# A change to a kernel

A Trainium2 kernel in raw Bass. Each change is traced through the code before it is run; then its result is given, and at the end why.

## The inputs

From the reference program:

~~~python
kernel_name = 'mk_xattn_ffn_d1_seqx_r8_5beb38'
~~~

The reference program's inputs, by name, type and shape:

~~~text
x: float32 [4, 256, 512]
ctx_1024: float32 [4, 64, 128]
mask_SxS2_ff0: float32 [256, 64]
L0_ffn_w1: float32 [1792, 512]
L0_ffn_w1_scale: float32 [14, 4]
L0_ffn_w3: float32 [1792, 512]
L0_ffn_w3_scale: float32 [14, 4]
L0_ffn_w2: float32 [512, 1792]
L0_ffn_w2_scale: float32 [4, 14]
~~~

## The kernel

This version passes the check below. Parts that the changes do not touch are left out, as marked.

~~~python
from contextlib import ExitStack
import numpy as np
import concourse.bass as bass
from concourse import mybir
F32 = mybir.dt.float32
F32R = mybir.dt.float32r
ALU = mybir.AluOpType
ACT = mybir.ActivationFunctionType
AX = mybir.AxisListType
P = 128
B, S, T, D, INTER = 4, 256, 64, 512, 1792
OCTS = D // P
GROUPS = 8
HALVES = T // 32
TB = S // 32
BLOCK = 2 * S
TILE = 128
CHUNKS = INTER // P
STEPS = B * CHUNKS
SLOTS = 3 * CHUNKS
EPS = 1e-5
SCALE = 0.25
RING = 9
# ... lines 24 to 26 left out
ATTS = 4
def chunk_of(n):
    return n % CHUNKS if n // CHUNKS % 2 == 0 else CHUNKS - 1 - n % CHUNKS
def plan_loads():
    loads, of_step, held = [], [], {}
    for n in range(STEPS):
        c = chunk_of(n)
        if c not in held:
            if len(held) < RING:
                slot, free = len(held), None
            else:
                after = [chunk_of(m) for m in range(n, STEPS)]
                last = {k: max(m for m in range(n) if chunk_of(m) == k) for k in held}
                out = max(held, key=lambda k: (after.index(k) if k in after else STEPS, -last[k]))
                slot, free = loads[held.pop(out)][1], last[out]
            held[c] = len(loads)
            loads.append((c, slot, free))
# ... lines 44 to 50 stand in the diff
    for m in range(EARLY, 3 * CHUNKS):
        at.setdefault((m - EARLY) * (SLOTS - 4) // (3 * CHUNKS - EARLY), []).append(divmod(m, 3))
    for k in range(CHUNKS, len(LOADS)):
        p, j = 1 + (k - CHUNKS) // LATER, (k - CHUNKS) % LATER
        for kind in range(3):
            at.setdefault(SLOTS * p + 3 * (3 + 2 * j) + 2 * kind, []).append((k, kind))
    return at
# ... lines 58 to 62 left out
SCORE = {at: q for q, at in OCTET_AT.items()}
SHIFT = {at + 3: q for q, at in OCTET_AT.items()}
VALUE = {at + 5: q for q, at in OCTET_AT.items()}
NORM_AT = {(1, 0): (0, 4), (1, 1): (32, 37), (2, 0): (34, 40), (2, 1): (SLOTS + 30, SLOTS + 35),
           (3, 0): (SLOTS + 32, SLOTS + 38), (3, 1): (2 * SLOTS + 30, 2 * SLOTS + 35)}
TURN = {turn: norm for norm, (turn, back) in NORM_AT.items()}
BACK = {back: norm for norm, (turn, back) in NORM_AT.items()}
def build(nc, xq, xr, kd, vd, mask, sel, scales, w1, w3, w2, out):
    with ExitStack() as ctx:
        def sb(name, shape, dt=F32):
            return ctx.enter_context(nc.sbuf_tensor(name, shape, dt))
        def sem(name):
            return ctx.enter_context(nc.semaphore(name))
        xs = sb("xs", [P, OCTS, B * S])
        kt = sb("kt", [P, B, GROUPS * HALVES, 32])
        vp = sb("vp", [P, B, OCTS, 32])
        mask_split = sb("mask_split", [P, S], F32R)
# ... lines 80 to 86 stand in the diff
        norms = 4 * B
        stat6 = sb("stat6", [P, norms, 6])
        mv = sb("mv", [P, norms, 2])
        ve = sb("ve", [P, norms])
        root = sb("root", [P, norms])
        newton = sb("newton", [P, norms, 2])
        rstd = sb("rstd", [P, norms])
        x_tok = sb("x_tok", [P, 2, D])
        xn = sb("xn", [P, OCTS, S])
        xn_hi = sb("xn_hi", [P, 2, OCTS, S], F32R)
        xn_lo = sb("xn_lo", [P, 2, OCTS, S], F32R)
        max2 = sb("max2", [P, 2, 32])
        maxs = sb("maxs", [P, 3, 32])
        max_rows = sb("max_rows", [P, 2, S], F32R)
        tops = sb("tops", [P, 2, 4, 4, 8])
        e = sb("e", [P, 3, 4, S])
# ... lines 103 to 118 stand in the diff
        zeros = h[:, :, :].rearrange("p k s -> p (k s)").bitcast(mybir.dt.bfloat16)[:, 0:BLOCK]
        h_hi = sb("h_hi", [P, H_BUFS, S], F32R)
        h_lo = sb("h_lo", [P, H_BUFS, S], F32R)
        s_ps = ctx.enter_context(nc.psum_tensor("s_ps", [P, 4, BLOCK], F32))
        f_ps = ctx.enter_context(nc.psum_tensor("f_ps", [P, 4, BLOCK], F32))
        y_ps, g_ps, u_ps = f_ps[:, 0:2, :], f_ps[:, 2, :], f_ps[:, 3, :]
        in_ident = sem("in_ident")
        in_sel = sem("in_sel")
        in_mask = sem("in_mask")
        in_scl = sem("in_scl")
        in_x = [sem(f"in_x{k}") for k in range(2 * B)]
        in_k = [sem(f"in_k{k}") for k in range(B)]
        in_v = [sem(f"in_v{k}") for k in range(B)]
        in_w = [[sem(f"in_w{kind}_{k}") for k in range(RAW)] for kind in range(3)]
        out_done = sem("out_done")
        const_pool = sem("const_pool")
        ident_done = sem("ident_done")
        const_act = sem("const_act")
        pick_done = sem("pick_done")
        sel_done = sem("sel_done")
        mask_done = sem("mask_done")
        scl_done = sem("scl_done")
        dve_link = sem("dve_link")
# ... lines 142 to 147 stand in the diff
        xn_done = sem("xn_done")
        xn_hi_done = sem("xn_hi_done")
        xn_lo_done = sem("xn_lo_done")
# ... lines 151 to 160 stand in the diff
        e_done = sem("e_done")
        v_done = sem("v_done")
        a_done = sem("a_done")
        r_done = sem("r_done")
# ... lines 165 to 170 left out
        th_done = sem("th_done")
        tg_done = sem("tg_done")
        h_done = sem("h_done")
        h_hi_done = sem("h_hi_done")
# ... lines 175 to 182 stand in the diff
            return s_ps[:, 2 + j, :] if which == 0 or b == 0 else s_ps[:, j, :]
        def tokens(b, j):
            return slice(b * S + j * TILE, b * S + (j + 1) * TILE)
        line = GROUPS * HALVES * P
        def key_rows(b, r):
            at = kd.offset + b * P * line + r * (16 * line + 32)
            return bass.AP(kd.tensor, at, [[64 * line, 2], [line, 16], [P, GROUPS * HALVES], [1, 32]])
# ... lines 190 to 193 left out
        def _(sp):
            def load_x(b):
                for j in range(2):
                    sp.dma_start(xs[:, :, tokens(b, j)], xr[b, :, :, j * TILE:(j + 1) * TILE]).then_inc(in_x[2 * b + j], 16)
            def load_keys(b):
                for r in range(4):
                    sp.dma_start(kt[32 * r:32 * r + 32, b, :, :], key_rows(b, r)).then_inc(in_k[b], 16)
            def load_values(b):
                sp.dma_start(vp[:, b, :, :], value_rows(b)).then_inc(in_v[b], 16)
            def load_weights(k):
                for kind in range(3):
                    if k >= RAW:
                        sp.wait_ge(w_lo_done[kind], k - RAW + 1)
                    sp.dma_start(w_raw[:, kind, k % RAW, :, :], [w1, w3, w2][kind][LOADS[k][0], :, :, :])\
                      .then_inc(in_w[kind][k % RAW], 16)
            def store(b):
                for half in range(2):
                    sp.wait_ge(y_taken, 2 * b + half + 1)
                    sp.dma_start(out[b // 2, :, 2 * half:2 * half + 2, b % 2 * S:b % 2 * S + S],
# ... lines 213 to 220 stand in the diff
            load_weights(1)
            load_x(1)
            load_keys(1)
            load_values(1)
# ... lines 225 to 234 left out
            sp.wait_ge(out_done, 16 * 2 * B)
        @block.tensor
        def _(pe):
            def warm(count):
                for _ in range(count):
                    pe.matmul(s_ps[:, 0, :], zeros[:, 0:P], zeros[:, :], start=True, stop=True)
            def turn(b, which, j):
                if which == 0:
                    pe.wait_ge(in_x[2 * b + j], 16)
                    if b >= 2:
                        pe.wait_ge(a_done, OCTS * b)
                else:
                    pe.wait_ge(r_done, OCTS * (b + 1))
                dst = t_bank(b, which, j)
                for o in range(OCTS):
                    last = pe.transpose(dst[:, o * P:(o + 1) * P], xs[:, o, tokens(b, j)], ident[:, :])
                last.then_inc(x_turned, 1)
            def back(b, which, j):
                k = nt(b, which, j)
                pe.wait_ge(ln_norm, k + 1)
                dst = t_bank(b, which, j)
                for o in range(OCTS):
                    last = pe.transpose(dst[:, o * P:(o + 1) * P], x_tok[:, k % 2, o * P:(o + 1) * P], ident[:, :])
                last.then_inc(x_back, 1)
            select = sel_p[:, :, :, :].rearrange("p w h t -> p (w h t)")
            def keys(b, o, r):
                return kt[32 * r:32 * r + 32, b, 4 * o:4 * o + 4, :].rearrange("p x t -> p (x t)")
            def token_masks(j, banks):
                for dst in banks:
                    pe.matmul(dst.rearrange("p (o x) -> p o x", o=OCTS), mask_split[:, j * TILE:(j + 1) * TILE],
                              select.unsqueeze(1).broadcast_to([P, OCTS, P]), start=True, stop=False, skip_group_check=True)
            def token_scores(j):
                pe.wait_ge(xn_done, j + 1)
                banks = [s_ps, f_ps][j]
                for o in range(OCTS):
                    for r in range(4):
# ... lines 271 to 312 stand in the diff
                    pe.wait_ge(xn_done, 2 * (b + 1))
                    pe.wait_ge(in_k[b], 16 * 4)
                for r in range(4):
                    if r == 3:
                        pe.wait_ge(a_done, q)
                    pe.matmul(s_ps[:, r, 0:S], select, mask_split[:, :], start=True, stop=False, skip_group_check=True)
                for r in range(4):
                    last = pe.matmul(s_ps[:, r, 0:S], keys(b, o, r), xn[32 * r:32 * r + 32, o, :], start=False, stop=False,
                                     skip_group_check=True)
                last.then_inc(s_done, 1)
            def shift(q):
                pe.wait_ge(m_done, q - OCTS + 1)
                if q == OCTS:
                    pe.wait_ge(sel_done, 2)
                for r in range(4):
                    last = pe.matmul(s_ps[:, r, 0:S], rowsel[:, r, :, :].rearrange("p w t -> p (w t)"), max_rows[:, q % 2, :],
                                     start=False, stop=True, skip_group_check=True)
                last.then_inc(sh_done, 1)
            def values(q):
# ... lines 332 to 339 stand in the diff
                    last = pe.matmul(dst[32 * r:32 * r + 32, S:2 * S], ones_p[:, :, :].rearrange("p w d -> p (w d)"),
                                     e[:, q % 3, r, :], start=True, stop=True)
                last.then_inc(v_done, 1)
            def attention(slot):
                if slot in VALUE:
                    values(VALUE[slot])
# ... lines 346 to 349 left out
                for j in range(2):
                    if slot in TURN:
                        turn(*TURN[slot], j)
                    if slot in BACK:
                        back(*BACK[slot], j)
            def hidden_half(n, kind):
# ... lines 356 to 360 left out
                if n == 0:
                    pe.wait_ge(a_done, OCTS)
# ... lines 363 to 366 left out
                dst = [g_ps, u_ps][kind][:, 0:S]
                for o in range(OCTS):
                    pe.matmul(dst, w_hi[:, ring, kind, o, :], xn_hi[:, b % 2, o, :], start=(o == 0), stop=False)
                    pe.matmul(dst, w_lo[:, ring, kind, o, :], xn_hi[:, b % 2, o, :], start=False, stop=False)
                    last = pe.matmul(dst, w_hi[:, ring, kind, o, :], xn_lo[:, b % 2, o, :], start=False, stop=(o == OCTS - 1))
                last.then_inc([g_done, u_done][kind], 1)
            def output_step(n):
# ... lines 374 to 382 left out
                for o in range(OCTS):
                    y = y_ps[:, o // 2, o % 2 * S:(o % 2 + 1) * S]
                    fresh = n % CHUNKS == 0 and o % 2 == 0
                    pe.matmul(y, w_hi[:, ring, 2, o, :], hi, start=fresh, stop=False, skip_group_check=True)
                    pe.matmul(y, w_hi[:, ring, 2, o, :], lo, start=False, stop=False, skip_group_check=True)
                    last = pe.matmul(y, w_lo[:, ring, 2, o, :], hi, start=False, stop=(n % CHUNKS == CHUNKS - 1),
                                     skip_group_check=True)
                    if o % 2 == 1:
                        last.then_inc(y_done, 1)
            def step(n):
# ... lines 393 to 396 left out
                if n < STEPS - CHUNKS:
                    attention(3 * n + 1)
                if n >= LAG:
                    output_step(n - LAG)
# ... lines 401 to 443 stand in the diff
                output_step(n)
        @block.vector
        def _(dve):
            links = [0]
            def after(ins):
                links[0] += 1
                ins.then_inc(dve_link, 1)
                return links[0]
            def link(ins):
                dve.wait_ge(dve_link, after(ins))
            def statistics(b, which, j):
# ... lines 455 to 461 stand in the diff
                dve.wait_ge(ln_rstd, k + 1)
                if k >= 2:
                    dve.wait_ge(x_back, k - 1)
                dve.tensor_scalar(x_tok[:, k % 2, :], t_bank(b, which, j), mv[:, k, 0:1], rstd[:, k:k + 1],
                                  ALU.subtract, ALU.mult).then_inc(ln_norm, 1)
            def low_half(b, j):
                dve.wait_ge(xn_hi_done, 2 * b + j + 1)
                at = (slice(None), b % 2, slice(None), slice(j * TILE, (j + 1) * TILE))
                dve.tensor_tensor(xn_lo[at], t_bank(b, 1, j).rearrange("p (o t) -> p o t", o=OCTS), xn_hi[at].bitcast(F32),
# ... lines 471 to 484 stand in the diff
                                       s_ps[:, :, 0:S].rearrange("p x (a c) -> p x a c", c=32), AX.X, ALU.max, apply_transpose=True))
                after(dve.tensor_reduce(max2[0:32, 1, :], max2[32:64, 0, :].unsqueeze(2), AX.X, ALU.max))
                link(dve.tensor_reduce(max2[64:96, 1, :], max2[96:128, 0, :].unsqueeze(2), AX.X, ALU.max))
                both = max2[:, :, :].rearrange("p k x -> p x k")
                after(dve.tensor_reduce(maxs[:, 0, :], both, AX.X, ALU.max))
                link(dve.tensor_reduce(maxs[:, 1, :].bitcast(F32R), both, AX.X, ALU.max, negate=True))
                with nc.allow_low_precision(reason="the low half of the maximum, after its rounded high half"):
                    link(dve.tensor_reduce(maxs[:, 2, :].bitcast(F32R), maxs[:, 0:2, :].rearrange("p k x -> p x k"), AX.X, ALU.add,
                                           negate=True))
                dve.wait_ge(a_done, q)
                parts = maxs[:, 1:3, :].rearrange("p k x -> p x k").unsqueeze(3)
                link(dve.transpose(rows[:, :].rearrange("p (x k c) -> p x k c", k=2, c=4), parts.broadcast_to([P, 32, 2, 4])))
                dve.wait_ge(sh_done, q - 1)
# ... lines 498 to 514 stand in the diff
                dve.scalar_tensor_tensor(out=tg[:, :], in0=th[:, :], scalar=1.0, in1=g_ps[:, 0:S], op0=ALU.add,
                                         op1=ALU.mult).then_inc(tg_done, 1)
            def hidden(n):
                dve.wait_ge(u_done, n + 1)
# ... lines 519 to 521 left out
                dve.tensor_tensor(h[:, n % 2, :], tg[:, :], u_ps[:, 0:S], ALU.mult).then_inc(h_done, 1)
            def output(b):
                dve.wait_ge(r_done, OCTS * (b + 1))
                for half in range(2):
                    dve.wait_ge(y_done, 2 * CHUNKS * b + 2 * (CHUNKS - 1) + half + 1)
                    stream = xs[:, 2 * half:2 * half + 2, b * S:(b + 1) * S]
                    dve.tensor_tensor(stream, y_ps[:, half, :].rearrange("p (o t) -> p o t", o=2), stream,
                                      ALU.add).then_inc(y_taken, 1)
            def round_weights(k, kind):
                c, slot, free = LOADS[k]
                dve.wait_ge(wd_done[kind], OCTS * (k + 1))
                if free is not None:
                    dve.wait_ge([g_done, u_done, y_done][kind], [1, 1, 2][kind] * (free + 1))
                dve.tensor_reduce(w_hi[:, slot, kind, :, :], w_raw[:, kind, k % RAW, :, :].unsqueeze(3), AX.X,
                                  ALU.max).then_inc(w_hi_done[kind], 1)
            def attention(slot):
                if slot - 1 in VALUE:
                    weigh(VALUE[slot - 1])
# ... lines 540 to 548 left out
            def step(n):
                for third in range(3):
# ... lines 551 to 555 left out
                        output(n // CHUNKS - 1)
                    if n < STEPS - CHUNKS:
                        attention(3 * n + third)
# ... lines 559 to 587 stand in the diff
            for n in range(STEPS):
                step(n)
            output(B - 1)
        @block.scalar
        def _(act):
            def first_half(b, j):
                act.wait_ge(x_back, nt(b, 0, j) + 1)
                if b >= 1:
                    act.wait_ge(s_done, OCTS * b)
                act.activation(xn[:, :, j * TILE:(j + 1) * TILE], t_bank(b, 0, j).rearrange("p (o t) -> p o t", o=OCTS),
                               ACT.Copy).then_inc(xn_done, 1)
            def high_half(b, j):
                act.wait_ge(x_back, nt(b, 1, j) + 1)
                if b >= 2:
                    act.wait_ge(u_done, CHUNKS * (b - 1))
# ... lines 603 to 613 stand in the diff
                if kind == 2 and k == 0:
                    act.wait_ge(scl_done, 1)
                for o in range(OCTS):
                    act.activation(raw[:, o, :], raw[:, o, :], ACT.Copy, scale=scl[:, LOADS[k][0], kind, o:o + 1]).then_inc(wd_done[kind], 1)
            def round_weights(k, kind):
                c, slot, free = LOADS[k]
                act.wait_ge(wd_done[kind], OCTS * (k + 1))
                if free is not None:
                    act.wait_ge([g_done, u_done, y_done][kind], [1, 1, 2][kind] * (free + 1))
                act.activation(w_hi[:, slot, kind, :, :], w_raw[:, kind, k % RAW, :, :], ACT.Copy).then_inc(w_hi_done[kind], 1)
            def attention(slot):
# ... lines 625 to 631 left out
                if slot - 1 in SHIFT:
                    exponent(SHIFT[slot - 1])
            def step(n):
                for third in range(3):
                    if third == 1:
                        act.wait_ge(g_done, n + 1)
                        act.activation(th[:, :], g_ps[:, 0:S], ACT.Tanh, scale=0.5).then_inc(th_done, 1)
                    if n < STEPS - CHUNKS:
                        attention(3 * n + third)
                    for k, kind in PIECES.get(3 * n + third, []):
                        dequantise(k, kind)
                        if kind in ROUNDED_BY_ACT:
                            round_weights(k, kind)
# ... lines 645 to 652 stand in the diff
            act.activation(mask_split[:, :], mask_raw[:, :], ACT.Copy).then_inc(const_act, 1)
            act.wait_ge(in_sel, 16)
            act.activation(sel_p[:, :, :, :], sel_raw[:, 0:HALVES, 0:2 * 32].rearrange("p h (w t) -> p w h t", w=2),
                           ACT.Copy).then_inc(const_act, 1)
# ... lines 657 to 678 stand in the diff
                step(n)
            act.wait_ge(h_done, STEPS)
            act.activation(h_hi[:, (STEPS - 1) % H_BUFS, :], h[:, (STEPS - 1) % 2, :], ACT.Copy).then_inc(h_hi_done, 1)
        @block.gpsimd
        def _(pool):
            links = [0]
            def link(ins):
                links[0] += 1
                ins.then_inc(pool_link, 1)
# ... lines 688 to 699 stand in the diff
                v, y, t, z = ve[:, k:k + 2], root[:, k:k + 2], newton[:, k:k + 2, 0], newton[:, k:k + 2, 1]
                link(pool.tensor_scalar(v, mv[:, k:k + 2, 1], EPS, None, ALU.add))
                link(pool.tensor_tensor(y, v, nhalf[:, :], ALU.pow))
                link(pool.tensor_tensor(t, y, y, ALU.mult))
                link(pool.tensor_tensor(z, t, v, ALU.mult))
                link(pool.tensor_scalar(t, z, -0.5, 1.5, ALU.mult, ALU.add))
                pool.tensor_tensor(rstd[:, k:k + 2], y, t, ALU.mult).then_inc(ln_rstd, 2)
            def add_attention(q):
                b, o = divmod(q, OCTS)
                pool.wait_ge(a_done, q + 1)
                if o == 0:
# ... lines 711 to 720 stand in the diff
                pool.tensor_tensor(w_lo[:, slot, kind, :, :], w_raw[:, kind, k % RAW, :, :], w_hi[:, slot, kind, :, :].bitcast(F32),
                                   ALU.subtract).then_inc(w_lo_done[kind], 1)
            def attention(slot):
                if slot - 1 in TURN:
                    roots_of(*TURN[slot - 1])
                if slot - 2 in VALUE:
                    add_attention(VALUE[slot - 2])
            def low_hidden(n):
# ... lines 729 to 731 left out
                pool.tensor_tensor(h_lo[:, n % H_BUFS, :], h[:, n % 2, :], h_hi[:, n % H_BUFS, :].bitcast(F32),
                                   ALU.subtract).then_inc(h_lo_done, 1)
            def step(n):
                for third in range(3):
# ... lines 736 to 739 left out
                    for k, kind in PIECES.get(3 * n + third - 2, []):
                        low(k, kind)
            pool.memset(zeros[:, :], 0.0).then_inc(const_pool, 1)
            pool.memset(nhalf[:, :], -0.5).then_inc(const_pool, 1)
            pool.memset(max2[:, :, :], 0.0).then_inc(const_pool, 1)
            pool.wait_ge(const_pool, 3)
            pool.memset(tops[:, :, :, :, :], 0.0).then_inc(const_pool, 1)
            pool.memset(ones_p[0:64, 0, :], 1.0).then_inc(const_pool, 1)
            pool.memset(ones_p[0:64, 1, :], 0.0).then_inc(const_pool, 1)
            pool.wait_ge(const_pool, 6)
            pool.memset(ones_p[64:128, 0, :], 0.0).then_inc(const_pool, 1)
# ... lines 751 to 774 stand in the diff
def kernel(x, ctx_1024, mask_SxS2_ff0, L0_ffn_w1, L0_ffn_w1_scale, L0_ffn_w3, L0_ffn_w3_scale,
           L0_ffn_w2, L0_ffn_w2_scale):
    import concourse.bacc as bacc
    from concourse.bass_utils import run_bass_kernel_spmd
    x6 = np.asarray(x).reshape(B, S, OCTS, 2, 4, 16)
    c = np.asarray(ctx_1024).reshape(B, HALVES, 32, GROUPS, 16)
    kd = np.zeros((B, 2, 4, 16, GROUPS // 2, 2, HALVES, 4, 32), np.float32)
    vd = np.zeros((B, 4, 32, GROUPS // 2, 2, HALVES, 4, 2, 16), np.float32)
    ck = c.transpose(0, 4, 3, 1, 2).reshape(B, 16, GROUPS // 2, 2, HALVES, 32)
    cv = c.transpose(0, 2, 3, 1, 4).reshape(B, 32, GROUPS // 2, 2, HALVES, 16)
    for r in range(4):
        for two in range(2):
            kd[:, two, r, :, :, two, :, r, :] = ck[:, :, :, two]
            vd[:, r, :, :, two, :, r, two, :] = cv[:, :, :, two]
    mask_t = np.asarray(mask_SxS2_ff0).T
    sel = np.zeros((2, T, HALVES + 1, 4, 32), np.float32)
    for t in range(T):
        sel[:, t, t // 32, :, t % 32] = 1.0 / SCALE
    for row in range(P):
# ... lines 794 to 821 left out
~~~

## The check

Each version is built for the chip and then run in the instruction-level simulator with its race detector on. The run must end, and the outputs must be finite and agree with the reference within bounds. A version can fail by a data race, a semaphore race, a deadlock, NaN or inf, wrong values, a read of memory that it has not written, or a refusal by the build. The simulator fills memory that was never written with NaN and refuses most reads of bytes that still belong to an earlier tile. The race detector takes semaphore waits and drains, with what follows from them, as order. Queue order serves between TensorE's matmuls and transposes, except in the row-tile case below; on another engine it does not order a compute instruction's write after an earlier compute instruction's read, whatever the distance. It also counts as data races, when nothing orders them, two engines on one PSUM bank and 32-partition quadrant, reads included; two matmuls from different row tiles of one tiling mode into one bank and quadrant; and two Pool instructions in which different Q7 cores both read or both write the same 16 partitions, the cores being counted from each operand's start partition. A wait on an engine's compute instruction covers its earlier compute instructions. Most reads of SBUF or PSUM bytes last written under another tensor's name are refused, padding included.

## Change 1, to the kernel above

~~~diff
--- before.py
+++ after.py
@@ -44,7 +44,7 @@
         of_step.append(held[c])
     return loads, of_step
 LOADS, LOAD_OF = plan_loads()
-EARLY = 7
+EARLY = 6
 LATER = CHUNKS - RING
 def piece_slots():
     at = {}
@@ -80,7 +80,7 @@
         sel_p = sb("sel_p", [P, 2, HALVES, 32], F32R)
         ident = sb("ident", [P, P])
         pick = sb("pick", [P, 4, 2])
-        pick_top = sb("pick_top", [P, 4, 8])
+        pick_top = sb("pick_top", [P, 8])
         rowsel = sb("rowsel", [P, 4, 2, T], F32R)
         ones_p = sb("ones_p", [P, 2, 16])
         nhalf = sb("nhalf", [P, 2])
@@ -103,16 +103,15 @@
         mask_raw = e[:, 1, 0, :]
         sel_raw = e[:, 1, 2:4, :].rearrange("p r s -> p (r s)")[:, 0:(HALVES + 1) * P].rearrange("p (h x) -> p h x", x=P)
         sums_t = sb("sums_t", [P, TB, 2, 16])
-        inv = sb("inv", [P, TB, 2])
+        inv = sb("inv", [P, 2 * TB, 2])
         rows = sb("rows", [P, S])
         att = sb("att", [P, ATTS, S])
         scl = sb("scl", [P, CHUNKS, 3, OCTS])
         w_raw = sb("w_raw", [P, 3, RAW, OCTS, P])
         w_hi = sb("w_hi", [P, RING, 3, OCTS, P], F32R)
         w_lo = sb("w_lo", [P, RING, 3, OCTS, P], F32R)
-        spare = w_hi[:, RING - 3:RING, :, :, :].rearrange("p k n o x -> p (k n o x)")
-        top_sel = spare[:, 0:4 * 8 * T].rearrange("p (r z t) -> p r z t", r=4, z=8)
-        top_rows = spare[:, 4 * 8 * T:4 * 8 * T + S]
+        top_sel = e[:, 2, 0:2, :].rearrange("p r s -> p (r s)").rearrange("p (z t) -> p z t", t=T)
+        top_rows = e[:, 2, 2, :]
         th = sb("th", [P, S])
         tg = sb("tg", [P, S])
         h = sb("h", [P, 2, S])
@@ -142,6 +141,7 @@
         pool_link = sem("pool_link")
         x_turned = sem("x_turned")
         ln_stat = sem("ln_stat")
+        ln_root = sem("ln_root")
         ln_rstd = sem("ln_rstd")
         ln_norm = sem("ln_norm")
         x_back = sem("x_back")
@@ -151,10 +151,8 @@
         xs_read = sem("xs_read")
         tok_done = sem("tok_done")
         top_max = sem("top_max")
-        top_done = sem("top_done")
         top_turned = sem("top_turned")
         rows_done = sem("rows_done")
-        s_half = sem("s_half")
         s_done = sem("s_done")
         m_done = sem("m_done")
         sh_done = sem("sh_done")
@@ -175,8 +173,10 @@
         h_lo_done = sem("h_lo_done")
         y_taken = sem("y_taken")
         FOURS = [s_ps, f_ps]
-        def o_bank(q):
-            return FOURS[q // 2][:, q % 2, :] if q < OCTS else s_ps[:, 3, :]
+        def half_exp(j, i):
+            return FOURS[j][:, :, i * S:(i + 1) * S], e[:, (2 * j + i) % 3, :, :]
+        def half_out(j):
+            return [s_ps[:, 2 - 2 * j + k, :] for k in range(2)]
         def t_bank(b, which, j):
             if (b, which) == (0, 0):
                 return f_ps[:, 2 + j, :]
@@ -213,8 +213,6 @@
                                  xs[:, 2 * half:2 * half + 2, b * S:(b + 1) * S]).then_inc(out_done, 16)
             sp.dma_start(sel_raw[:, HALVES, :], sel[:, HALVES, :]).then_inc(in_ident, 16)
             load_x(0)
-            sp.dma_start(mask_raw[:, :], mask).then_inc(in_mask, 16)
-            sp.dma_start(sel_raw[:, 0:HALVES, :], sel[:, 0:HALVES, :]).then_inc(in_sel, 16)
             sp.dma_start(scl[:, :, :, :], scales).then_inc(in_scl, 16)
             load_weights(0)
             load_values(0)
@@ -271,42 +269,58 @@
                         last = pe.matmul(banks[:, r, o * P:(o + 1) * P], xn[32 * r:32 * r + 32, o, j * TILE:(j + 1) * TILE],
                                          keys(0, o, r), start=False, stop=(o == OCTS - 1), skip_group_check=True)
                 last.then_inc(tok_done, 1)
-            def turn_tops(j):
-                pe.wait_ge(top_done, j + 1)
-                pe.transpose(f_ps[:, 0, j * P:(j + 1) * P], tops[:, j, :, :, :].rearrange("p r k z -> p (r k z)"),
-                             ident[:, :]).then_inc(top_turned, 1)
-            def pair_scores(pair):
-                banks = FOURS[pair]
+            def half_scores(j):
+                banks = FOURS[j]
+                at = slice(j * TILE, (j + 1) * TILE)
+                pe.wait_ge(top_max, j + 1)
+                pe.transpose(banks[:, 3, 0:P], tops[:, j, :, :, :].rearrange("p r k z -> p (r k z)"), ident[:, :]).then_inc(top_turned, 1)
                 for r in range(4):
-                    pe.matmul(banks[:, r, :].rearrange("p (i s) -> p i s", i=2), select,
-                              mask_split[:, :].unsqueeze(1).broadcast_to([P, 2, S]), start=True, stop=False, skip_group_check=True)
-                for i in range(2):
+                    if r == 3:
+                        pe.wait_ge(rows_done, j + 1)
+                    pe.matmul(banks[:, r, :].rearrange("p (o s) -> p o s", o=OCTS), select,
+                              mask_split[:, at].unsqueeze(1).broadcast_to([P, OCTS, TILE]), start=True, stop=False, skip_group_check=True)
+                for o in range(OCTS):
                     for r in range(4):
-                        last = pe.matmul(banks[:, r, i * S:(i + 1) * S], keys(0, 2 * pair + i, r),
-                                         xn[32 * r:32 * r + 32, 2 * pair + i, :], start=False, stop=False, skip_group_check=True)
+                        last = pe.matmul(banks[:, r, o * TILE:(o + 1) * TILE], keys(0, o, r), xn[32 * r:32 * r + 32, o, at],
+                                         start=False, stop=False, skip_group_check=True)
                 last.then_inc(s_done, 2)
-            def pair_shift(pair):
-                banks = FOURS[pair]
-                for i in range(2):
-                    q = 2 * pair + i
+            def half_shift(j):
+                if j == 0:
+                    pe.wait_ge(sel_done, 1)
+                at = slice(j * TILE, (j + 1) * TILE)
+                for o in range(OCTS):
                     for r in range(4):
-                        last = pe.matmul(banks[:, r, i * S:(i + 1) * S], top_sel[:, r, 2 * q:2 * q + 2, :].rearrange("p w t -> p (w t)"),
-                                         top_rows, start=False, stop=True, skip_group_check=True)
+                        row = slice(32 * r, 32 * r + 32)
+                        last = pe.matmul(FOURS[j][:, r, o * TILE:(o + 1) * TILE],
+                                         top_sel[row, 2 * o:2 * o + 2, :].rearrange("p w t -> p (w t)"), top_rows[row, at],
+                                         start=False, stop=True, skip_group_check=True)
                 last.then_inc(sh_done, 2)
-            def sum_turn_input():
-                for j in range(2):
-                    for o in range(OCTS):
-                        last = pe.matmul(t_bank(0, 1, j)[:, o * P:(o + 1) * P], xs[:, o, tokens(0, j)], ident[:, :],
-                                         start=(o == 0), stop=False, skip_group_check=True)
+            def half_values(j, i):
+                if (j, i) == (0, 0):
+                    pe.wait_ge(in_v[0], 16)
+                pe.wait_ge(e_done, 2 if j == 0 else 3 + i)
+                weights = half_exp(j, i)[1]
+                values, sums = [dst[:, i * S:(i + 1) * S] for dst in half_out(j)]
+                for o in range(2):
+                    for r in range(4):
+                        pe.matmul(values[32 * r:32 * r + 32, o * TILE:(o + 1) * TILE], vp[:, 0, 2 * i + o, :],
+                                  weights[:, r, o * TILE:(o + 1) * TILE], start=True, stop=True, skip_group_check=True)
+                for r in range(4):
+                    last = pe.matmul(sums[32 * r:32 * r + 32, :], ones_p[:, :, :].rearrange("p w d -> p (w d)"), weights[:, r, :],
+                                     start=True, stop=True, skip_group_check=True)
+                last.then_inc(v_done, 1)
+            def sum_turn_input(j):
+                pe.wait_ge(a_done, 2)
+                for o in range(OCTS):
+                    last = pe.matmul(t_bank(0, 1, j)[:, o * P:(o + 1) * P], xs[:, o, tokens(0, j)], ident[:, :],
+                                     start=(o == 0), stop=False, skip_group_check=True)
                 last.then_inc(xs_read, 1)
-            def sum_turn_attention():
-                for o in range(OCTS):
-                    pe.wait_ge(a_done, o + 1)
-                    for j in range(2):
-                        last = pe.matmul(t_bank(0, 1, j)[:, o * P:(o + 1) * P], att[:, o, j * TILE:(j + 1) * TILE], ident[:, :],
-                                         start=False, stop=(o == OCTS - 1), skip_group_check=True)
-                        if o == OCTS - 1:
-                            last.then_inc(x_turned, 1)
+            def sum_turn_attention(j):
+                pe.wait_ge(a_done, 2 * j + 2)
+                for o in range(OCTS):
+                    last = pe.matmul(t_bank(0, 1, j)[:, o * P:(o + 1) * P], att[:, o, j * TILE:(j + 1) * TILE], ident[:, :],
+                                     start=False, stop=(o == OCTS - 1), skip_group_check=True)
+                last.then_inc(x_turned, 1)
             def scores(q):
                 b, o = divmod(q, OCTS)
                 if o == 0:
@@ -332,8 +346,8 @@
                 b, o = divmod(q, OCTS)
                 if o == 0:
                     pe.wait_ge(in_v[b], 16)
-                pe.wait_ge(e_done, q + 1 if b > 0 else q // 2 * 2 + 2)
-                dst = o_bank(q)
+                pe.wait_ge(e_done, q + 1)
+                dst = s_ps[:, 3, :]
                 for r in range(4):
                     pe.matmul(dst[32 * r:32 * r + 32, 0:S], vp[:, b, o, :], e[:, q % 3, r, :], start=True, stop=True)
                 for r in range(4):
@@ -401,43 +415,37 @@
                 if n < STEPS - CHUNKS:
                     attention(3 * n + 2)
             pe.wait_ge(const_pool, 3)
-            warm(6)
+            warm(7)
             pe.wait_ge(ident_done, 1)
             turn(0, 0, 0)
             turn(0, 0, 1)
-            warm(3)
+            warm(4)
             pe.wait_ge(const_act, 2)
             pe.wait_ge(mask_done, 1)
             token_masks(0, [s_ps[:, r, :] for r in range(4)])
+            token_masks(1, [f_ps[:, r, :] for r in range(2)])
             back(0, 0, 0)
-            token_masks(1, [f_ps[:, r, :] for r in range(2)])
+            back(0, 0, 1)
             pe.wait_ge(in_k[0], 16 * 4)
             token_scores(0)
-            back(0, 0, 1)
             pe.wait_ge(xn_done, 2)
             token_masks(1, [f_ps[:, r, :] for r in range(2, 4)])
             token_scores(1)
-            pe.wait_ge(top_max, 1)
-            pair_scores(0)
-            pe.wait_ge(top_max, 2)
-            turn_tops(0)
-            turn_tops(1)
-            pe.wait_ge(rows_done, 1)
-            pe.wait_ge(sel_done, 1)
-            pair_shift(0)
-            pair_scores(1)
-            pair_shift(1)
-            values(0)
-            values(1)
-            sum_turn_input()
-            values(2)
-            values(3)
-            sum_turn_attention()
-            pe.wait_ge(x_turned, 4)
+            half_scores(0)
+            half_shift(0)
+            half_scores(1)
+            half_shift(1)
+            for j in range(2):
+                for i in range(2):
+                    half_values(j, i)
+            for j in range(2):
+                sum_turn_input(j)
+            for j in range(2):
+                sum_turn_attention(j)
             warm(8)
             back(0, 1, 0)
             back(0, 1, 1)
-            warm(4)
+            warm(5)
             for n in range(STEPS):
                 step(n)
             for n in range(STEPS - LAG, STEPS):
@@ -455,7 +463,18 @@
                 k = nt(b, which, j)
                 dve.wait_ge(x_turned, k + 1)
                 link(dve.bn_stats(stat6[:, k, :], t_bank(b, which, j)))
-                dve.bn_aggr(mv[:, k, :], stat6[:, k, :]).then_inc(ln_stat, 1)
+                if b > 0:
+                    dve.bn_aggr(mv[:, k, :], stat6[:, k, :]).then_inc(ln_stat, 1)
+                else:
+                    link(dve.bn_aggr(mv[:, k, :], stat6[:, k, :]))
+                    dve.tensor_scalar(ve[:, k:k + 1], mv[:, k, 1:2], EPS, None, ALU.add).then_inc(ln_stat, 1)
+            def newton_of(k):
+                dve.wait_ge(ln_stat, k + 1)
+                dve.wait_ge(ln_root, k + 1)
+                v, y, t, z = ve[:, k:k + 1], root[:, k:k + 1], newton[:, k, 0:1], newton[:, k, 1:2]
+                link(dve.tensor_scalar(t, y, y, v, ALU.mult, ALU.mult))
+                link(dve.tensor_scalar(z, t, -0.5, 1.5, ALU.mult, ALU.add))
+                dve.tensor_tensor(rstd[:, k:k + 1], y, z, ALU.mult).then_inc(ln_rstd, 1)
             def normalise(b, which, j):
                 k = nt(b, which, j)
                 dve.wait_ge(ln_stat, k + 1)
@@ -471,14 +490,19 @@
                                   ALU.subtract).then_inc(xn_lo_done, 1)
             def token_maxima(j):
                 dve.wait_ge(tok_done, j + 1)
-                top = tops[:, j, :, :, :]
-                dve.tensor_reduce(top[:, :, 0, :], [s_ps, f_ps][j][:, :, :].rearrange("p r (z t) -> p r z t", t=T), AX.X,
+                dve.tensor_reduce(tops[:, j, :, 0, :], FOURS[j][:, :, :].rearrange("p r (z t) -> p r z t", t=T), AX.X,
                                   ALU.max).then_inc(top_max, 1)
-                dve.wait_ge(top_max, j + 1)
-                link(dve.tensor_reduce(top[:, :, 1, :].bitcast(F32R), top[:, :, 0, :].unsqueeze(3), AX.X, ALU.max, negate=True))
-                with nc.allow_low_precision(reason="the low half of the maximum, after its rounded high half"):
-                    dve.tensor_reduce(top[:, :, 2, :].bitcast(F32R), top[:, :, 0:2, :].rearrange("p r k z -> p r z k"), AX.X, ALU.add,
-                                      negate=True).then_inc(top_done, 1)
+            def half_weigh(j):
+                values, sums = half_out(j)
+                blocks = xn[:, 2 * j:2 * j + 2, :].rearrange("p o s -> p (o s)").rearrange("p (a c) -> p a c", c=32)
+                inverse = x_tok[:, j, :]
+                dve.wait_ge(v_done, 2 * j + 2)
+                link(dve.transpose(blocks, sums.rearrange("p (a c) -> p a c", c=32)))
+                link(dve.reciprocal(inv[:, :, :], blocks.rearrange("p a (w d) -> p a w d", w=2)[:, :, :, 0]))
+                link(dve.transpose(inverse.rearrange("p (a w d) -> p a w d", w=2, d=16),
+                                   inv[:, :, :].unsqueeze(3).broadcast_to([P, 2 * TB, 2, 16])))
+                dve.tensor_tensor(att[:, :, j * TILE:(j + 1) * TILE], values.rearrange("p (o t) -> p o t", o=OCTS),
+                                  inverse.rearrange("p (o t) -> p o t", o=OCTS), ALU.mult).then_inc(a_done, 2)
             def maxima(q):
                 dve.wait_ge(s_done, q + 1)
                 link(dve.tensor_reduce(max2[:, 0, :].rearrange("p (a x) -> p x a", x=4),
@@ -498,17 +522,15 @@
                 dve.tensor_reduce(max_rows[:, q % 2, :], rows[:, :].unsqueeze(2), AX.X, ALU.max).then_inc(m_done, 1)
                 dve.wait_ge(m_done, q - OCTS + 1)
             def weigh(q):
-                src = o_bank(q)
+                src = s_ps[:, 3, :]
                 dve.wait_ge(v_done, q + 1)
                 link(dve.transpose(sums_t[:, :, :, :].rearrange("p a w d -> p a (w d)"),
                                    src[:, S:2 * S].rearrange("p (a c) -> p a c", c=32)))
-                link(dve.reciprocal(inv[:, :, :], sums_t[:, :, :, 0]))
-                if q >= 1:
-                    dve.wait_ge(a_done, q)
+                link(dve.reciprocal(inv[:, 0:TB, :], sums_t[:, :, :, 0]))
+                dve.wait_ge(a_done, q)
                 link(dve.transpose(rows[:, :].rearrange("p (a w d) -> p a w d", w=2, d=16),
-                                   inv[:, :, :].unsqueeze(3).broadcast_to([P, TB, 2, 16])))
-                if q >= ATTS:
-                    dve.wait_ge(r_done, q - ATTS + 1)
+                                   inv[:, 0:TB, :].unsqueeze(3).broadcast_to([P, TB, 2, 16])))
+                dve.wait_ge(r_done, max(q - ATTS + 1, OCTS))
                 dve.tensor_tensor(att[:, q % ATTS, :], src[:, 0:S], rows[:, :], ALU.mult).then_inc(a_done, 1)
             def gate(n):
                 dve.wait_ge(th_done, n + 1)
@@ -559,29 +581,28 @@
                     for k, kind in PIECES.get(3 * n + third - 1, []):
                         if kind not in ROUNDED_BY_ACT:
                             round_weights(k, kind)
-            dve.wait_ge(const_pool, 8)
             dve.wait_ge(in_ident, 16)
-            dve.tensor_reduce(pick_top[:, :, :], sel_raw[:, HALVES, :].rearrange("p (r k z) -> p r z k", k=4, z=8)[:, :, :, 1:3],
-                              AX.X, ALU.add, negate=True).then_inc(pick_done, 1)
+            dve.tensor_reduce(ident[:, :], sel_raw[:, HALVES, :].unsqueeze(2), AX.X, ALU.max, negate=True).then_inc(ident_done, 1)
+            dve.tensor_reduce(pick_top[:, :], sel_raw[:, HALVES, :].rearrange("p (r k z) -> p z r k", r=4, k=4)[:, :, :, 0], AX.X,
+                              ALU.add).then_inc(pick_done, 1)
             dve.tensor_reduce(pick[:, :, :], sel_raw[:, HALVES, :].rearrange("p (w x k c) -> p x w k c", w=2, x=8, k=2)[:, 0:4, :, :, 0],
                               AX.X, ALU.add, negate=True).then_inc(pick_done, 1)
             statistics(0, 0, 0)
             statistics(0, 0, 1)
-            dve.wait_ge(const_act, 2)
-            dve.tensor_tensor(mask_split[T:P, :], mask_raw[T:P, :], mask_split[T:P, :].bitcast(F32), ALU.subtract).then_inc(mask_done, 1)
+            newton_of(0)
             normalise(0, 0, 0)
+            newton_of(1)
             normalise(0, 0, 1)
+            dve.wait_ge(const_pool, 8)
             token_maxima(0)
             token_maxima(1)
-            round_weights(0, 1)
-            round_weights(0, 2)
-            for q in range(OCTS):
-                weigh(q)
+            half_weigh(0)
+            half_weigh(1)
             statistics(0, 1, 0)
             statistics(0, 1, 1)
-            round_weights(1, 1)
-            round_weights(1, 2)
+            newton_of(2)
             normalise(0, 1, 0)
+            newton_of(3)
             normalise(0, 1, 1)
             low_half(0, 0)
             low_half(0, 1)
@@ -603,11 +624,21 @@
                 act.activation(xn_hi[:, b % 2, :, j * TILE:(j + 1) * TILE],
                                t_bank(b, 1, j).rearrange("p (o t) -> p o t", o=OCTS), ACT.Copy).then_inc(xn_hi_done, 1)
             def exponent(q):
-                act.wait_ge(sh_done, q + 1 if q >= OCTS else q // 2 * 2 + 2)
-                if q >= 3:
-                    act.wait_ge(v_done, q - 2)
-                src = s_ps[:, :, 0:S] if q >= OCTS else FOURS[q // 2][:, :, q % 2 * S:q % 2 * S + S]
-                act.activation(e[:, q % 3, :, :], src, ACT.Exp, scale=SCALE).then_inc(e_done, 1)
+                act.wait_ge(sh_done, q + 1)
+                act.wait_ge(v_done, q - 2)
+                act.activation(e[:, q % 3, :, :], s_ps[:, :, 0:S], ACT.Exp, scale=SCALE).then_inc(e_done, 1)
+            def half_exponent(j, i):
+                act.wait_ge(sh_done, 2 * j + 2)
+                if (j, i) == (1, 1):
+                    act.wait_ge(v_done, 1)
+                src, dst = half_exp(j, i)
+                act.activation(dst, src, ACT.Exp, scale=SCALE).then_inc(e_done, 1)
+            def maximum_rows(j):
+                act.wait_ge(top_turned, j + 1)
+                act.activation(top_rows[:, j * TILE:(j + 1) * TILE], FOURS[j][:, 3, 0:P], ACT.Copy).then_inc(rows_done, 1)
+            def early(k, kind):
+                dequantise(k, kind)
+                round_weights(k, kind)
             def dequantise(k, kind):
                 raw = w_raw[:, kind, k % RAW, :, :]
                 act.wait_ge(in_w[kind][k % RAW], 16 * (k // RAW + 1))
@@ -645,8 +676,8 @@
                     if third == 0 and n > 0:
                         act.wait_ge(h_done, n)
                         act.activation(h_hi[:, (n - 1) % H_BUFS, :], h[:, (n - 1) % 2, :], ACT.Copy).then_inc(h_hi_done, 1)
-            act.wait_ge(in_ident, 16)
-            act.activation(ident[:, :], sel_raw[:, HALVES, :], ACT.Copy, scale=-1.0).then_inc(ident_done, 1)
+            act.dma_start(mask_raw[:, :], mask).then_inc(in_mask, 16)
+            act.dma_start(sel_raw[:, 0:HALVES, 0:2 * 32], sel[:, 0:HALVES, 0:2 * 32]).then_inc(in_sel, 16)
             for r in range(4):
                 act.dma_start(kt[32 * r:32 * r + 32, 0, :, :], key_rows(0, r)).then_inc(in_k[0], 16)
             act.wait_ge(in_mask, 16)
@@ -657,22 +688,16 @@
             first_half(0, 0)
             first_half(0, 1)
             act.wait_ge(in_scl, 16)
-            dequantise(0, 0)
-            round_weights(0, 0)
-            dequantise(0, 1)
-            dequantise(0, 2)
-            act.wait_ge(top_turned, 2)
-            act.activation(top_rows, f_ps[:, 0, 0:S], ACT.Copy).then_inc(rows_done, 1)
-            exponent(0)
-            exponent(1)
-            exponent(2)
-            exponent(3)
-            dequantise(1, 0)
-            round_weights(1, 0)
-            dequantise(1, 1)
-            dequantise(1, 2)
-            dequantise(2, 0)
-            round_weights(2, 0)
+            early(0, 0)
+            maximum_rows(0)
+            early(0, 1)
+            maximum_rows(1)
+            for j in range(2):
+                for i in range(2):
+                    half_exponent(j, i)
+            early(0, 2)
+            for kind in range(3):
+                early(1, kind)
             high_half(0, 0)
             high_half(0, 1)
             for n in range(STEPS):
@@ -688,12 +713,7 @@
                 pool.wait_ge(pool_link, links[0])
             def root_of(k):
                 pool.wait_ge(ln_stat, k + 1)
-                v, y, t, z = ve[:, k:k + 1], root[:, k:k + 1], newton[:, k, 0:1], newton[:, k, 1:2]
-                link(pool.tensor_scalar(v, mv[:, k, 1:2], EPS, None, ALU.add))
-                link(pool.tensor_tensor(y, v, nhalf[:, 0:1], ALU.pow))
-                link(pool.tensor_scalar(t, y, y, v, ALU.mult, ALU.mult))
-                link(pool.tensor_scalar(z, t, -0.5, 1.5, ALU.mult, ALU.add))
-                pool.tensor_tensor(rstd[:, k:k + 1], y, z, ALU.mult).then_inc(ln_rstd, 1)
+                pool.tensor_tensor(root[:, k:k + 1], ve[:, k:k + 1], nhalf[:, 0:1], ALU.pow).then_inc(ln_root, 1)
             def roots_of(b, which):
                 k = nt(b, which, 0)
                 pool.wait_ge(ln_stat, k + 2)
@@ -711,10 +731,15 @@
                     pool.wait_ge(in_x[2 * b], 16)
                     pool.wait_ge(in_x[2 * b + 1], 16)
                     pool.wait_ge(x_turned, nt(b, 0, 1) + 1)
-                if q == 0:
-                    pool.wait_ge(xs_read, 1)
                 stream = xs[:, o, b * S:(b + 1) * S]
                 pool.tensor_tensor(stream, stream, att[:, q % ATTS, :], ALU.add).then_inc(r_done, 1)
+            def half_add(j):
+                pool.wait_ge(a_done, 2 * j + 2)
+                pool.wait_ge(in_x[j], 16)
+                pool.wait_ge(x_turned, j + 1)
+                pool.wait_ge(xs_read, j + 1)
+                stream = xs[:, :, tokens(0, j)]
+                pool.tensor_tensor(stream, stream, att[:, :, j * TILE:(j + 1) * TILE], ALU.add).then_inc(r_done, 2)
             def low(k, kind):
                 slot = LOADS[k][1]
                 pool.wait_ge(w_hi_done[kind], k + 1)
@@ -751,24 +776,26 @@
             pool.memset(ones_p[64:128, 1, :], 1.0).then_inc(const_pool, 1)
             pool.wait_ge(const_pool, 8)
             pool.wait_ge(pick_done, 1)
-            pool.tensor_copy(top_sel, pick_top[:, :, :].unsqueeze(3).broadcast_to([P, 4, 8, T])).then_inc(sel_done, 1)
+            pool.tensor_copy(top_sel, pick_top[:, :].unsqueeze(2).broadcast_to([P, 8, T])).then_inc(sel_done, 1)
+            pool.wait_ge(sel_done, 1)
+            pool.wait_ge(const_act, 1)
+            pool.tensor_tensor(mask_split[T:P, :], mask_raw[T:P, :], mask_split[T:P, :].bitcast(F32), ALU.subtract).then_inc(mask_done, 1)
+            pool.wait_ge(mask_done, 1)
             for k in range(2):
                 root_of(k)
             pool.wait_ge(pick_done, 2)
             pool.tensor_copy(rowsel[:, :, :, :], pick[:, :, :].unsqueeze(3).broadcast_to([P, 4, 2, T])).then_inc(sel_done, 1)
             pool.wait_ge(in_scl, 16)
             pool.tensor_scalar(scl[:, :, 2, :], scl[:, :, 2, :], 0.5, None, ALU.mult).then_inc(scl_done, 1)
-            low(0, 0)
-            low(0, 1)
-            low(0, 2)
+            for kind in range(3):
+                low(0, kind)
             low(1, 0)
-            low(2, 0)
             root_of(2)
             root_of(3)
+            half_add(0)
             low(1, 1)
+            half_add(1)
             low(1, 2)
-            for q in range(OCTS):
-                add_attention(q)
             for n in range(STEPS):
                 step(n)
             low_hidden(STEPS - 1)
~~~

### Trace

1. Hunks in diff order.
 - EARLY 7→6: piece schedule.
 - pick_top becomes [P,8]; inv becomes [P,16,2].
 - top_sel and top_rows move from w_hi into `e[:, 2, ...]`.
 - New semaphore ln_root; top_done and s_half go.
 - half_exp/half_out replace o_bank.
 - The SP loads of mask and selectors move to the ACT queue.
 - PE: half_scores, half_shift, half_values, and a sum_turn pair per token half.
 - PE main order: both backs precede token_scores(0), and `pe.wait_ge(x_turned, 4)` goes.
 - DVE: ve, newton_of, half_weigh (scratch in xn and x_tok), ident, new picks; the early round_weights leave.
 - ACT: half_exponent, maximum_rows, early.
 - Pool: root_of shrinks to the pow; half_add; the mask subtraction arrives.

2. EARLY. m=6 is (2,0), now at slot 0; m=7 lands at 38//36=1; m=24, (8,0), at 19; m=41, (13,2), at 36. Step 13 starts at slot 39, and Pool's `low` runs two slots after its piece, at 38 at the latest. The prologue does k=0 and 1 with all kinds, m=0..5, which is exactly what EARLY skips. The ring arithmetic agrees.

3. w_hi_done. ACT now raises it for k=0 and 1 in every kind, while the step loop lets DVE raise kinds outside ROUNDED_BY_ACT. Can a wait be met by either engine? DVE's round_weights(2, kind) first waits `wd_done[kind]` ≥ 12, raised by ACT's dequantise of k=2, after ACT's early(1, kind). So ACT's increments come first, and waits for 1 and 2 can only be met by ACT.

4. ln_rstd. DVE raises it 1..4; Pool's roots_of adds 2 for later norms. Pool waits `ln_stat` ≥ k+2, raised by DVE statistics that follow newton_of(3) in DVE order, so the increments are ordered. newton_of itself waits ln_stat and ln_root, and both intermediate results use `link`. bn_aggr is linked before ve is formed. The DVE chain has no unguarded read.

5. Slot e[:,1]. mask_raw and sel_raw live there; half_exponent(0,1) overwrites it. Readers are ACT's two copies (const_act 2), Pool's subtraction (mask_done 1), and DVE's ident and picks. PE waits the first two, and top_max covers the DVE reads. ACT waits sh_done 2 from that PE stream. The selector DMA brings only columns 0:64, which is all sel_p reads.

6. Slots e[:,2] and e[:,0]. Pool writes top_sel (8×64=512 floats, rows 0 and 1) and ACT writes top_rows (row 2). half_shift(0) waits sel_done 1, and rows_done 1 comes inside half_scores(0). half_exponent(1,0) overwrites slot 2 only after sh_done 4, which is half_shift(1). Slot 0 is reused by (1,1) after v_done 1, the reader half_values(0,0). Later exponent(4), (5) and (6) use slots 1, 2 and 0 with v_done 2, 3 and 4: the matching readers.

7. Values of the shift. Assuming the selector page is minus identity (ident is its negation; the fill lines are left out), pick_top[p,z] is the sum over r of column 32r+z, so −1 where p%32==z. After the transpose, partition 32r+z holds the maximum of bank r, group z. The 32-row product gives −max[r, 2o+w] on key rows w*64+t, and token_maxima's groups of 64 give z=2o+w too. Rows with k>0 meet zero weights and are finite, since tops is cleared first; DVE waits const_pool 8 before filling it.

8. Row tiles. keys and the new top_sel both take partitions 32r and write bank r, so a bank sees one row tile. The mask products take the whole array, as token_masks does.

9. PSUM around half_scores. The transpose goes to bank 3 after top_max j+1. ACT reads bank 3 after top_turned, while PE may write only banks 0..2 until rows_done j+1. Could PE and ACT wait in a circle? ACT does maximum_rows(1) before any half_exponent; PE reaches half_scores(1) needing only sel_done and rows_done 1 beforehand. No circle. DVE's token_maxima(1) reads f_ps while PE is in s_ps.

10. half_values. j=0 writes s_ps banks 2 and 3 after e_done 2, when both exponents from s_ps are done. j=1 writes banks 0 and 1 after e_done 3, then 4, while ACT reads f_ps and DVE reads banks 2 and 3. Every product starts and stops alone, so the bits that the Trainium skill's PSUM page says a starting matmul clears per bank and quadrant cost no partial sum. ones_p reaches PE through DVE's const_pool 8 and top_max.

11. half_weigh. xn's last PE readers are half_scores, before v_done 2 in PE order; the next writer, first_half(1), waits x_back 5, hence later DVE work. inv is [P,16,2] for 512/32=16 blocks; its read is linked before the second half rewrites it. x_tok[:,j] is read by the final product, which is not linked: does normalise(0,1,j) overwrite it unordered? Statistics waits x_turned 3+j, raised after PE's `a_done` ≥ 2j+2, the very increment on that product. Ordered. Only one tensor input is in PSUM.

12. sum_turn and warm. sum_turn_input(0) and (1) write banks 2 and 3 after a_done 2, when half_weigh(0) is finished with them. Does warm(8) into s_ps bank 0 meet half_weigh(1)'s read? sum_turn_attention(1) first waits a_done 4, so the removed x_turned wait is not needed there. Statistics read banks 2 and 3 after the matching increment, and back waits ln_norm. hidden_half's a_done 4 and half_values' e_done 4 free f_ps.

13. Pool. The mask subtraction starts at partition 64, so its cores are counted differently from full-width neighbours. `pool.wait_ge(sel_done, 1)` stands before it and `pool.wait_ge(mask_done, 1)` after, and const_act 1 orders ACT's copy. half_add waits a_done, xs_read and x_turned per half, so PE has read xs before it changes. r_done reaches 4, and weigh(4) waits `max(1, OCTS)`=4 before reusing att.

14. Progress. Pool's low(0,2) waits ACT's early(0,2), behind half_exponent(1,1), which needs v_done 1 and sh_done 4; neither needs later Pool work. scl_done precedes it on Pool. root_of(2) needs x_turned 3, obtainable without Pool. half_add follows, needing only xs_read and a_done. Nothing waits on itself.

15. Weighing. Counters come out at s_done, sh_done, v_done, e_done, a_done and r_done = 4 before the loop, as the steady waits expect. The riskiest new access is x_tok used as inverse scratch, closed by `pe.wait_ge(a_done, 2 * j + 2)` leading to x_turned. The left-out lines (ROUNDED_BY_ACT, the start of step) leave small doubt. The forecast is a pass.

Verdict before the run: it passes the check (chance of passing: 82 in 100).

### Result

The version passed the check. It also gave the right result on a Trainium2 chip.

## Why change 1 passed

A near version failed with a data race:

~~~text
RaceCondition: Serialization hazard (Pool instruction with Q7 core 4 reading SBUF partitions 64-79 then Pool instruction with Q7 core 0 reading SBUF partitions 64-79): the earlier instruction is Pool instruction #13 and engine Pool is only synchronized with Pool instructions through #12 when the current instruction issues; two Q7 cores both reading, or both writing, the same 16 SBUF partitions at the same time can corrupt data and hang the Pool engine (seen on trn2 hardware). Make the Pool engine wait for the earlier instruction's completion before it issues the current one.
Earlier instruction:
[cut]
~~~

From that version to this one:

~~~diff
--- before.py
+++ after.py
@@ -282,6 +282,7 @@
                 for o in range(OCTS):
                     for r in range(4):
-                        pe.matmul(banks[:, r, o * TILE:(o + 1) * TILE], keys(0, o, r), xn[32 * r:32 * r + 32, o, at],
-                                  start=False, stop=False, skip_group_check=True)
+                        last = pe.matmul(banks[:, r, o * TILE:(o + 1) * TILE], keys(0, o, r), xn[32 * r:32 * r + 32, o, at],
+                                         start=False, stop=False, skip_group_check=True)
+                last.then_inc(s_done, 2)
             def half_shift(j):
                 if j == 0:
@@ -777,6 +778,8 @@
             pool.wait_ge(pick_done, 1)
             pool.tensor_copy(top_sel, pick_top[:, :].unsqueeze(2).broadcast_to([P, 8, T])).then_inc(sel_done, 1)
+            pool.wait_ge(sel_done, 1)
             pool.wait_ge(const_act, 1)
             pool.tensor_tensor(mask_split[T:P, :], mask_raw[T:P, :], mask_split[T:P, :].bitcast(F32), ALU.subtract).then_inc(mask_done, 1)
+            pool.wait_ge(mask_done, 1)
             for k in range(2):
                 root_of(k)
~~~

The most fragile place is the mask subtraction that the change adds to Pool, on `mask_split[T:P, :]`. It starts at partition 64, so core 0 handles partitions 64-79. In the instruction before it, `pool.tensor_copy(top_sel, ...)`, the operands start at 0, so core 4 handles those partitions.

The rule comes from the message and the check's text: two Q7 cores must not both read, or both write, the same 16 partitions unless a wait or an explicit drain orders them. The Trainium skill's GPSIMD page adds that a Pool instruction does not hold back the next one.

`pool.wait_ge(sel_done, 1)` supplies the order here. The near version lacks it and reported core 4 and then core 0 reading 64-79. The message does not name its lines. #13 is likely the `top_sel` copy. The reading half also fits, because memsets read no operand.

`pool.wait_ge(mask_done, 1)` guards the other side in the same way. `root_of(0)` reads `ve` and `nhalf` from partition 0, so core 4 would again meet core 0's partitions. Removing that wait alone was not run.

The message calls the hazard real on trn2. The passing version also gave the right result on a chip.

The trace in hindsight. Step 13 decided it: it saw the start at partition 64 and quoted both waits around the subtraction, and the near run confirms the first. Step 15 instead ranked the `x_tok` scratch as riskiest; the near run failed at Pool.

Step 9 is false in "needing only sel_done and rows_done 1 beforehand": `half_scores(0)` also waits `top_max` 1. Step 14 is false in "needing only xs_read and a_done": `half_add` also waits `in_x[j]` at 16 and `x_turned` at j+1. Its "obtainable without Pool" is false too: `x_turned` 3 needs Pool's `sel_done` 1 and the roots. All of these come earlier, so no hang follows.

Steps 3, 7 and 11 leaned on left-out lines (`ROUNDED_BY_ACT`, the selector fill, `nt`); the pass settles those doubts for this version.

To carry over. When a change moves work to Pool on operands that start at another partition than its neighbours' operands, check for a completion wait both before and after it, even where the neighbours share no tensor.
